# A change to a kernel

A Trainium2 kernel in Tile. Each change is traced through the code before it is run; then its result is given, and at the end why.

## The inputs

From the reference program:

~~~python
kernel_name = 'mk_gnn_resnorm_d2_gnn_r32_04fd47'
~~~

The reference program's inputs, by name, type and shape:

~~~text
x: float32 [3125, 128]
src: int32 [100000]
dst: int32 [100000]
edge_attr_16: float32 [100000, 16]
edge_type_4: int32 [100000]
L0_gnn_W: float32 [128, 128]
L0_gnn_b: float32 [128]
L1_gnn_rel_emb: float32 [4, 8]
L1_gnn_W_l: float32 [4, 128, 512]
L1_gnn_b_l: float32 [4, 512]
L1_gnn_W_r: float32 [4, 128, 512]
L1_gnn_b_r: float32 [4, 512]
L1_gnn_W_e: float32 [4, 24, 512]
L1_gnn_att: float32 [4, 4, 128]
L1_gnn_bias: float32 [4, 128]
L1_gnn_gate: float32 [4]
L1_gnn_g1: float32 [128]
L1_gnn_bt1: float32 [128]
L1_gnn_g2: float32 [128]
L1_gnn_bt2: float32 [128]
L1_gnn_Wf1: float32 [128, 256]
L1_gnn_bf1: float32 [256]
L1_gnn_Wf2: float32 [256, 128]
L1_gnn_bf2: float32 [128]
~~~

## The kernel

This version passes the check below. Parts that the changes do not touch are left out, as marked.

~~~python
from contextlib import ExitStack
import concourse.bass as bass
import concourse.tile as tile
from concourse import mybir
from concourse.bass import ds
from concourse.masks import make_identity
from concourse._compat import with_exitstack
F32 = mybir.dt.float32
I32 = mybir.dt.int32
U16 = mybir.dt.uint16
BF16 = mybir.dt.bfloat16
AF = mybir.ActivationFunctionType
OP = mybir.AluOpType
AX = mybir.AxisListType
ENG = mybir.EngineType
PSUM = bass.MemoryType.PSUM
DRAM = bass.MemoryType.DRAM
P = 128
N = 3125
E = 100000
F = 128
R = 4
H = 4
HC = H * F
DE = 16
DR = 8
NB = P - DE
NBLK = -(-N // NB)
# ... lines 29 to 33 left out
NT = (E + NK * (P - 1)) // P
NTC = -(-NT // P)
PW = 2 + DE
TW = HC + H
BIG = 1.0e30
EPS = 1.0e-5
SLOPE = 0.2
# ... lines 41 to 43 left out
def general(ctx: ExitStack, tc: tile.TileContext, a, out):
    nc = tc.nc
    NLAST = N - (NBLK - 1) * NB
    consts = ctx.enter_context(tc.tile_pool(name="consts", bufs=1))
    dram = ctx.enter_context(tc.tile_pool(name="dram", bufs=1, space=DRAM))
    sorted_d = dram.tile([P * NT, PW], F32, name="sorted_d")
    acc0_d = dram.tile([NT + 1, NB, F + 1], F32, name="acc0_d")
    h_d = dram.tile([NBLK * NB, F], F32, name="h_d")
    tab_d = dram.tile([NK, P, TW], F32, name="tab_d")
    acc1_d = dram.tile([NT + 1, NB, TW], F32, name="acc1_d")
    def bcast(src, n, parts):
        return bass.AP(tensor=src.tensor, offset=src.offset, ap=[[0, parts], [1, n]])
    ident = consts.tile([P, P], F32, name="ident")
# ... lines 57 to 60 left out
    ones = consts.tile([P, P], F32, name="ones")
# ... lines 62 to 69 left out
    with tc.tile_pool(name="srt", bufs=1) as srt, tc.tile_pool(name="srt2", bufs=3) as srt2, \
            tc.tile_pool(name="srtp", bufs=1, space=PSUM) as srtp:
# ... lines 72 to 100 left out
        nc.vector.scalar_tensor_tensor(key_b, blk, float(R), typ_i, op0=OP.mult, op1=OP.add)
# ... lines 102 to 168 left out
        for keep, of in ((keep0, blk_i), (keep1, key_f)):
# ... lines 170 to 196 left out
    edges = ctx.enter_context(tc.tile_pool(name="edges", bufs=1))
    sp = edges.tile([P, NT, PW], F32, name="sp")
    nc.sync.dma_start(sp, sorted_d.rearrange("(p t) w -> p t w", p=P))
    def src_of(t):
        return bass.IndirectOffsetOnAxis(ap=sp[:, t, 0:1].bitcast(I32), axis=0)
    h_all = edges.tile([NB, NBLK, F], F32, name="h_all")
    with tc.tile_pool(name="l0c", bufs=1) as l0c, tc.tile_pool(name="l0", bufs=4) as l0, \
            tc.tile_pool(name="l0p", bufs=4, space=PSUM) as l0p:
# ... lines 205 to 210 left out
        z0 = l0c.tile([NB, TW], F32, name="z0")
# ... lines 212 to 214 left out
        accp = l0.tile([NB, F + 1], F32, name="acc0")
# ... lines 216 to 223 left out
            ps = l0p.tile([NB, F + 1], F32, name="ps0")
            nc.tensor.matmul(ps, s, g, start=True, stop=True)
            acc = l0.tile([NB, F + 1], F32, name="acc0")
# ... lines 227 to 237 left out
        st = pool.tile([NB, 6], F32, name="bst", bufs=3)
        nc.vector.bn_stats(st, x)
        nc.vector.bn_aggr(mv, st)
    with tc.tile_pool(name="m0c", bufs=1) as m0c, tc.tile_pool(name="m0", bufs=3) as m0, \
            tc.tile_pool(name="m0p", bufs=2, space=PSUM) as m0p:
        w0 = m0c.tile([F, F], F32, name="w0")
        nc.sync.dma_start(w0, a["L0_gnn_W"])
        b0 = m0c.tile([NB, F], F32, name="b0")
        nc.sync.dma_start(b0, bcast(a["L0_gnn_b"], F, NB))
        r_all = m0c.tile([NB, NBLK, F], F32, name="r_all")
        mv = m0c.tile([NB, NBLK, 2], F32, name="mv0")
        for b in range(NBLK):
            n = NB if b < NBLK - 1 else NLAST
            xb = m0.tile([NB, F], F32, name="xb")
# ... lines 252 to 261 left out
            mean = m0.tile([NB, F], F32, name="mean")
# ... lines 263 to 282 left out
    l1c = ctx.enter_context(tc.tile_pool(name="l1c", bufs=1))
    wl = l1c.tile([F, R, TW], F32, name="wl")
    att = l1c.tile([P, R, HC], F32, name="att")
# ... lines 286 to 289 left out
    with tc.tile_pool(name="tbc", bufs=1) as tbc, tc.tile_pool(name="tb", bufs=2) as tb, \
            tc.tile_pool(name="tbp", bufs=2, space=PSUM) as tbp:
        wr = tbc.tile([F, R, TW], F32, name="wr")
        nc.scalar.dma_start(wr[:, :, :HC], a["L1_gnn_W_r"].rearrange("r f h -> f r h"))
        we = tbc.tile([DE, R, TW], F32, name="we")
        nc.scalar.dma_start(we[:, :, :HC], a["L1_gnn_W_e"][:, 0:DE, :].rearrange("r d h -> d r h"))
        cw = tbc.tile([DR + 2, R, HC], F32, name="cw")
# ... lines 297 to 299 left out
        cr = tbc.tile([DR + 2, R], F32, name="cr")
# ... lines 301 to 303 left out
        cb = tbc.tile([NB, R, TW], F32, name="cb")
        for r in range(R):
            cp = tbp.tile([NB, HC], F32, name="xp")
# ... lines 307 to 309 left out
        def with_att(w, n):
            for r in range(R):
                tmp = tb.tile([P, HC], F32, name="tmp")
# ... lines 313 to 322 left out
        for b in range(NBLK):
            htp = tbp.tile([F, NB], F32, name="htp")
            nc.tensor.transpose(htp, h_all[:, b], ident[:NB, :NB])
            ht = tb.tile([F, NB], F32, name="ht")
            nc.scalar.activation(ht, htp, AF.Copy)
            row = tb.tile([NB, R, TW], F32, name="row")
            xa = tbp.tile([NB, R, H], F32, name="xa")
            for r in range(R):
                xp = tbp.tile([NB, HC], F32, name="xp")
# ... lines 332 to 336 left out
    with tc.tile_pool(name="at", bufs=3) as at, tc.tile_pool(name="atp", bufs=1, space=PSUM) as atp:
# ... lines 338 to 340 left out
        mp = at.tile([NB, H], F32, name="m", bufs=6)
        nc.vector.memset(mp, -BIG)
        chain = {"acc": accp, "m": mp}
        def stage_a(t):
            d = T[t] = {}
            d["hs"] = at.tile([P, F], F32, name="hs", bufs=9)
            nc.gpsimd.indirect_dma_start(
                out=d["hs"], out_offset=None, in_=h_d,
                in_offset=src_of(t))
# ... lines 350 to 384 left out
        def stage_d(t):
# ... lines 386 to 389 left out
            tm = at.tile([NB, H], F32, name="tm")
# ... lines 391 to 394 left out
            me = at.tile([NB, H], F32, name="meff")
# ... lines 396 to 438 left out
    with tc.tile_pool(name="fc", bufs=1) as fc, tc.tile_pool(name="fw", bufs=1) as fw, \
            tc.tile_pool(name="fp", bufs=2, space=PSUM) as fp:
# ... lines 441 to 472 left out
        for b in range(NBLK):
# ... lines 474 to 507 left out
            tmp = fw.tile([NB, F], F32, name="tmp")
# ... lines 509 to 513 left out
        for b in range(NBLK):
# ... lines 515 to 518 left out
            tp = fp.tile([F, NB], F32, name="hm")
# ... lines 520 to 556 left out
WW = 16
UQ, UP = 80, 152
WA = 32
WQ = 64
TT = 784
TR = 112
TC = TT // TR
GT = 8
NGR = TT // GT
NQ = TT // 4
NP = 3200
NB2 = NP // P
NPW = NP + WQ
XW = HC + H
RW = 4 * P + 2
LO = -1.0e28
class Ordered:
    def __init__(self, tc, engine):
        self.tc, self.engine, self.last = tc, engine, None
    def __getattr__(self, name):
        f = getattr(self.engine, name)
        def issue(*args, **kw):
            ins = f(*args, **kw)
            if self.last is not None:
                self.tc.add_manual_dep(ins.ins, self.last,
                                       mybir.DependencyInfo(mybir.DependencyClass.NoSync, mybir.DependencyReason.DATA),
                                       reason="order of issue")
            self.last = ins.ins.name
# ... lines 585 to 591 stand in the diff
@with_exitstack
def gnn_kernel(ctx: ExitStack, tc: tile.TileContext, a, out):
    nc = tc.nc
    fp_ = ctx.enter_context(tc.tile_pool(name="flag", bufs=1))
    flag = fp_.tile([1, 1], I32, name="flag")
    windows(tc, a, out, flag)
    v = nc.values_load(flag[0:1, 0:1], min_val=0, max_val=1,
                       skip_runtime_bounds_check_because="a comparison's result")
    with tc.If(v > 0):
        general(tc, a, out)
@with_exitstack
def windows(ctx: ExitStack, tc: tile.TileContext, a, out, flag):
    nc = tc.nc
    cst = ctx.enter_context(tc.tile_pool(name="cst", bufs=1))
    dram = ctx.enter_context(tc.tile_pool(name="fdram", bufs=1, space=DRAM))
    S = {}
    seg_d = S["seg_d"] = dram.tile([TT, P], BF16, name="seg_d")
    rm_d = S["rm_d"] = dram.tile([TT, RW], BF16, name="rm_d")
    fl_d = dram.tile([3, TT], F32, name="fl_d")
    eam_d = dram.tile([NQ, P, 512], F32, name="eam_d")
    xl_d = dram.tile([NP * R, XW], F32, name="xl_d")
    xr_d = dram.tile([NP * R * 2, HC], F32, name="xr_d")
    h_d = dram.tile([NB2, P, F], F32, name="fh_d")
    ident = cst.tile([P, P], F32, name="f_ident")
    loc_e = cst.tile([P, TT], BF16, name="loc_e")
    xli_e = S["xli_e"] = cst.tile([P, TT], I32, name="xli_e")
    typ_e = cst.tile([P, TT], BF16, name="typ_e")
    d0_i = S["d0_i"] = cst.tile([1, TT], I32, name="d0_i")
# ... lines 620 to 622 left out
    iw = cst.tile([P, P], F32, name="iw")
    pid = cst.tile([P, 1], I32, name="pid")
    ir = cst.tile([P, R], F32, name="ir")
    attw = cst.tile([P, H, 2, WA], F32, name="attw")
    vw = cst.tile([P, 2, WA], F32, name="vw")
    tng = cst.tile([P, TT, R], BF16, name="tng")
    rv = cst.tile([P, NQ], F32, name="rv")
    weh = cst.tile([P, HC], F32R, name="weh")
    wel = cst.tile([P, HC], F32R, name="wel")
    make_identity(nc, ident)
    nc.gpsimd.iota(iw, pattern=[[1, P]], base=0, channel_multiplier=0, allow_small_or_imprecise_dtypes=True)
    nc.gpsimd.iota(pid, pattern=[[0, 1]], base=0, channel_multiplier=1)
    nc.gpsimd.iota(ir, pattern=[[1, R]], base=0, channel_multiplier=0, allow_small_or_imprecise_dtypes=True)
    def bcast(src, n, parts):
        return bass.AP(tensor=src.tensor, offset=src.offset, ap=[[0, parts], [1, n]])
    def of_tile(t, col):
        return bass.IndirectOffsetOnAxis(ap=col[:, t:t + 1], axis=0)
    xr_n = xr_d.rearrange("(n k) c -> n k c", k=2 * R)
    def node(t, eng):
        return nc.values_load(d0_i[0:1, t:t + 1], engines=[eng], min_val=0, max_val=N - 1,
                              skip_runtime_bounds_check_because="a node's number")
    def onehot8(pool, g, w, ve=nc.vector):
        o = pool.tile([P, GT, w], F32, name="oh")
        ve.tensor_tensor(o, loc_e[:, g * GT:(g + 1) * GT].unsqueeze(2).to_broadcast([P, GT, w]),
                         iw[:, :w].unsqueeze(1).to_broadcast([P, GT, w]), op=OP.is_equal)
        return o
    def ints(pool, name, op, v, op2=None, v2=None):
        t = pool.tile([P, 1], I32, name=name)
        nc.vector.tensor_scalar(t, pid, v, v2, op0=op, op1=op2) if op2 else \
            nc.vector.tensor_scalar(t, pid, v, None, op0=op)
        f = pool.tile([P, 1], F32, name=name + "f")
        nc.vector.tensor_copy(f, t)
        return f
# ... lines 656 to 665 stand in the diff
            def rows(name, key, pad, eng):
                t = pr.tile([TR, TC, P], I32, name=name)
                nc.vector.memset(t[:, TC - 1], pad)
                v = a[key]
                eng.dma_start(t[:, :TC - 1], v[0:n0].rearrange("(c p e) -> p c e", p=TR, e=P))
                eng.dma_start(t[:full, TC - 1], v[n0:n0 + full * P].rearrange("(p e) -> p e", e=P))
                eng.dma_start(t[full:full + 1, TC - 1, :E - n0 - full * P],
                              v[n0 + full * P:E].rearrange("(o e) -> o e", o=1))
                return t
            def floats(name, t):
                f = pr.tile([TR, TC, P], F32, name=name)
                nc.vector.tensor_copy(f, t)
                return f
            def to_e(dst_t, f):
                for c0, c1 in ((0, 4), (4, TC)):
                    tp = prp.tile([P, 4, TR], F32, name="tp")
                    for c in range(c0, c1):
                        nc.tensor.transpose(tp[:, c - c0], f[:, c], ident[:TR, :TR])
                    nc.vector.tensor_copy(dst_t[:, c0 * TR:c1 * TR].rearrange("p (c t) -> p c t", t=TR),
                                          tp[:, :c1 - c0])
# ... lines 686 to 695 stand in the diff
            ones = pr.tile([P, 1], F32, name="ones")
            nc.vector.memset(ones, 1.0)
# ... lines 698 to 704 stand in the diff
            for i, e in enumerate((0, P - 1)):
                fp_ = prp.tile([TC, TR], F32, name="fp_")
                nc.tensor.transpose(fp_, dst[:, :, e], ident[:TR, :TR])
                nc.vector.tensor_copy(fl[:, i], fp_)
            ti = pr.tile([TC, TR], F32, name="ti")
            nc.gpsimd.iota(ti, pattern=[[1, TR]], base=0, channel_multiplier=TR,
                           allow_small_or_imprecise_dtypes=True)
            w0 = fl[:, 2]
            nc.vector.tensor_copy(w0, fl[:, 0])
            kd = pr.tile([TC, 2, TR], F32, name="kd")
            for k, t1 in ((2, 4 * UP), (4, 4 * UQ)):
                v0 = w0.rearrange("c (a k) -> c a k", k=k)
                df, mk = (kd[:, i].rearrange("c (a k) -> c a k", k=k) for i in range(2))
                nc.vector.tensor_scalar(kd[:, 1], ti, float(t1), None, op0=OP.is_lt)
                nc.vector.tensor_tensor(df, v0[:, :, 0:1].to_broadcast([TC, TR // k, k]), v0, op=OP.subtract)
                nc.vector.tensor_mul(df, df, mk)
                nc.vector.tensor_add(w0, w0, kd[:, 0])
            nc.sync.dma_start(fl_d.rearrange("i (c p) -> c i p", p=TR), fl)
            rfl = pr.tile([16, 3, TT], F32, name="rfl")
            nc.sync.dma_start(rfl.rearrange("p i t -> p (i t)"),
                              bass.AP(tensor=fl_d.tensor, offset=fl_d.offset, ap=[[0, 16], [1, 3 * TT]]))
            rF, rL, rB = (rfl[:, i] for i in range(3))
            wt = prp.tile([TR, TC], F32, name="fp_")
            nc.tensor.transpose(wt, w0, ident[:TC, :TC])
            loc = pr.tile([TR, TC, P], F32, name="loc")
            nc.vector.tensor_tensor(loc, dst, wt.unsqueeze(2).to_broadcast([TR, TC, P]), op=OP.subtract)
            to_e(loc_e, loc)
            lastt = E // P
# ... lines 733 to 739 left out
            tm = l0c.tile([P, TT, R], BF16, name="tmr")
            nc.vector.tensor_tensor(tm, typ_e.unsqueeze(2).to_broadcast([P, TT, R]),
                                    ir.unsqueeze(1).to_broadcast([P, TT, R]), op=OP.is_equal)
            seg = pr.tile([TR, TC, P], BF16, name="seg")
            nc.vector.scalar_tensor_tensor(seg, loc, float(R), typ, op0=OP.mult, op1=OP.add)
            nc.sync.dma_start(seg_d.rearrange("(c p) e -> p c e", p=TR), seg)
            rm = pr.tile([TR, TC, RW], BF16, name="rm")
            b, k, f, l = (rm[:, :, o:o + P] for o in (0, P + 2, 2 * P + 2, 3 * P + 2))
            nc.vector.memset(k[:, :, 0:1], 0.0)
            nc.vector.tensor_tensor(k[:, :, 1:], dst[:, :, 1:], dst[:, :, :P - 1], op=OP.is_equal)
            nc.vector.tensor_scalar(b, k, 1.0, BIG, op0=OP.subtract, op1=OP.mult)
            nc.vector.memset(rm[:, :, P:P + 2], -BIG)
            nsr = pr.tile([TR, TC], F32, name="nsr")
            nc.vector.tensor_tensor(nsr, dst[:, :, 0], dst[:, :, P - 1], op=OP.not_equal)
            nc.vector.tensor_tensor(src, dst, dst[:, :, 0:1].to_broadcast([TR, TC, P]), op=OP.is_equal)
            nc.vector.tensor_tensor(f, src, nsr.unsqueeze(2).to_broadcast([TR, TC, P]), op=OP.mult)
            nc.vector.tensor_tensor(l, dst, dst[:, :, P - 1:].to_broadcast([TR, TC, P]), op=OP.is_equal)
            nc.sync.dma_start(rm_d.rearrange("(c p) x -> p c x", p=TR), rm)
            nc.vector.tensor_tensor(src[:, :, 1:], dst[:, :, 1:], dst[:, :, :P - 1], op=OP.is_lt)
            nc.vector.tensor_reduce(bad[:TR, 0:1], src[:, :, 1:], AX.XY, OP.add)
            sj = pr.tile([1, TT], F32, name="sj")
            def count(j, n):
                nc.vector.tensor_reduce(bad[0:1, j:j + 1], sj[:, :n], AX.X, OP.add)
            rF4, rL4 = (x[0:1].rearrange("p (u i) -> p u i", i=4) for x in (rF, rL))
            for j, (w, x, y) in enumerate((
                    (W, rF[0:1], rL[0:1]), (WQ - WW + 1, rF4[:, :, 0], rF4[:, :, 3]),
                    (WW, rF4[:, :UQ, 0], rL4[:, :UQ, 3]), (WW, rF[0:1, 4 * UQ:4 * UP:2], rL[0:1, 4 * UQ + 1:4 * UP:2]))):
                n = x.shape[1]
                nc.vector.scalar_tensor_tensor(sj[:, :n], x, float(w - 1), y, op0=OP.add, op1=OP.is_lt)
                count(1 + j, n)
            nc.vector.tensor_tensor(sj[:, :TT - 1], rF[0:1, 1:], rL[0:1, :TT - 1], op=OP.is_lt)
# ... lines 771 to 778 stand in the diff
            nc.vector.tensor_reduce(bs, bp, AX.X, OP.add)
            nc.vector.tensor_scalar(flag, bs, 0.0, None, op0=OP.is_gt)
            lk = pr.tile([16, TT, 2], F32, name="lk")
            nc.vector.memset(lk[:, 0, 0:1], 0.0)
            nc.vector.tensor_tensor(lk[:, 1:, 0], rF[:, 1:], rL[:, :TT - 1], op=OP.is_equal)
            nc.vector.tensor_tensor(lk[:, :, 1], rF, rL, op=OP.is_equal)
            lkf = lk.rearrange("p t i -> p (t i)")
            nc.vector.tensor_scalar(tb[:, :2 * TT], lkf, 1.0, BIG, op0=OP.subtract, op1=OP.mult)
            nc.vector.memset(tb[:, 2 * TT:], -BIG)
            nc.vector.tensor_copy(tk, lkf)
            nsv = ns2.rearrange("p (t i) -> p t i", i=2)
            nc.vector.memset(nsv[:, :, 1], 1.0)
# ... lines 791 to 1008 stand in the diff
            tc.tile_pool(name="atp", bufs=1, space=PSUM) as atp:
        p64, p16 = ints(ac, "p64", OP.logical_shift_right, 1), ints(ac, "p16", OP.bitwise_and, 15)
        p4, pi = ints(ac, "p4", OP.bitwise_and, 3), ints(ac, "pi", OP.logical_shift_right, 5)
        pu = ints(ac, "pu", OP.logical_shift_right, 2, OP.bitwise_and, 4)
        ph = ints(ac, "ph", OP.logical_shift_right, 2, OP.bitwise_and, 3)
        pq = ac.tile([P, 1], F32, name="pq")
        nc.vector.tensor_add(pq, pi, pu)
        pqh = ac.tile([P, 1], F32, name="pqh")
        nc.vector.scalar_tensor_tensor(pqh, pq, float(H), ph, op0=OP.mult, op1=OP.add)
        def sel(name, n, f):
            t = ac.tile([P, n], F32, name=name)
            nc.vector.tensor_scalar(t, iw[:, :n], f, None, op0=OP.is_equal)
            return t
        hrsel, qm, rsum, rsel = sel("hrsel", 16, p16), sel("qm", GT, pq), sel("rsum", 32, pqh), sel("rsel", R, p4)
        tps = atp.tile([16, P], F32, name="row", bufs=2)
        nc.tensor.transpose(tps, hrsel, ident)
# ... lines 1025 to 1027 left out
        nc.scalar.dma_start(gw, bcast(a["L1_gnn_gate"], R, P))
        gs = ac.tile([P, 2], F32, name="gs")
        nc.vector.tensor_reduce(gs[:, 0:1], gw, AX.X, OP.max)
        nc.vector.tensor_scalar(gw, gw, gs[:, 0:1], None, op0=OP.subtract)
        nc.scalar.activation(gw, gw, AF.Exp)
        nc.vector.tensor_reduce(gs[:, 1:2], gw, AX.X, OP.add)
        nc.vector.reciprocal(gs[:, 1:2], gs[:, 1:2])
# ... lines 1035 to 1040 left out
        RG, EG = 3, 2 * GT
# ... lines 1042 to 1049 left out
        Q, G = {}, {}
        pe, ve, act, pool, sp = (Ordered(tc, e) for e in (nc.tensor, nc.vector, nc.scalar, nc.gpsimd, nc.sync))
# ... lines 1052 to 1054 left out
        def load_rows(u):
# ... lines 1056 to 1058 left out
            d["sg"] = at.tile([P, 512], BF16, name="sg", bufs=3)
            sv = S["seg_d"][u * 4:u * 4 + 4, :]
            sp.dma_start(d["sg"], bass.AP(tensor=sv.tensor, offset=sv.offset, ap=[[0, P], [1, 512]]))
            if u % 2 == 0:
                g = G[u // 2] = {}
                g["rm"] = at.tile([P, RW], BF16, name="rm", bufs=5)
                rv_ = S["rm_d"][u * 4:u * 4 + 8, :]
# ... lines 1066 to 1076 left out
        def load(u):
            d = Q[u]
            d["xl"] = at.tile([P, 4, XW], F32, name="xl", bufs=10)
            for i in range(4):
                pool.indirect_dma_start(out=d["xl"][:, i], out_offset=None, in_=xl_d,
                                        in_offset=of_tile(u * 4 + i, S["xli_e"]))
        def onehots(u):
            d = Q[u]
            d["oh"] = at.tile([P, 512], F32R, name="oht", bufs=2)
            ve.tensor_scalar(d["oh"], d["sg"], p64, None, op0=OP.is_equal)
# ... lines 1087 to 1160 left out
        def ends_p(g):
            d = G[g]
            d["xp"] = atp.tile([16, GT, 4], F32, name="sm_p")
            pe.matmul(d["xp"], hrsel, d["x"], start=True, stop=True)
        def ends(g):
            xp = G[g]["xp"]
# ... lines 1167 to 1172 left out
        def joint(g):
            c0, n = g * 2 * GT, min(WJ, 2 * TT - g * 2 * GT)
            k0 = g % RG * EG
# ... lines 1176 to 1230 left out
        def joined4(g):
            d = G[g]
            wp = d["wp"]
            oh = onehot8(at, g, WA, ve)
# ... lines 1235 to 1245 left out
        def spread(u):
            d = Q[u]
            d["ohq"] = at.tile([P, P], F32, name="ohq")
            ve.tensor_scalar(d["ohq"], iw, rv[:, u:u + 1], None, op0=OP.is_equal)
# ... lines 1250 to 1253 left out
        def add_sums_p(u):
            d = Q[u]
            d["fo"] = atp.tile([P, P], F32, name="fo")
            pe.matmul(d["fo"], d["ags"], d["ohq"], start=True, stop=True)
        def add_sums(u):
            fo = Q.pop(u)["fo"]
# ... lines 1260 to 1306 left out
    with tc.tile_pool(name="fc", bufs=1) as fc, tc.tile_pool(name="fw", bufs=3) as fw, \
            tc.tile_pool(name="fp", bufs=2, space=PSUM) as fp:
# ... lines 1309 to 1336 left out
        def stats(mv, x):
            st = fw.tile([P, 6], F32, name="fst")
            nc.vector.bn_stats(st, x)
            nc.vector.bn_aggr(mv, st)
# ... lines 1341 to 1351 left out
            tmp = fw.tile([P, F], F32, name="tmp")
# ... lines 1353 to 1417 left out
~~~

## The check

Each version is built for the chip and then run in the instruction-level simulator with its race detector on. The run must end, and the outputs must be finite and agree with the reference within bounds. A version can fail by a data race, a semaphore race, a deadlock, NaN or inf, wrong values, a read of memory that it has not written, or a refusal by the build. The simulator fills memory that was never written with NaN and refuses most reads of bytes that still belong to an earlier tile. Tile gives a tile its slot at its first write; tiles of one tag take their slots in the order in which the code first writes them, while other ready work may be reordered; a deadlock over slots is found when the kernel is built.

## Change 1, to the kernel above

~~~diff
--- before.py
+++ after.py
@@ -585,7 +585,7 @@
             return ins
         return issue
 def behind(b):
-    return min(NGR, -(-int(TT * (P * (b + 1) / N) ** 0.5 + 6) // GT))
+    return min(NQ, -(-int(TT * (P * (b + 1) / N) ** 0.5 + 6) // 4))
 def windows_of(u):
     k = 4 if u < UQ else 2 if u < UP else 1
     return [(i, k) for i in range(0, 4, k)]
@@ -656,10 +656,12 @@
     with tc.tile_pool(name="l0c", bufs=1) as l0c:
         acc0 = l0c.tile([P, 2, NPW], F32, name="acc0")
         src_e = l0c.tile([P, TT], I32, name="src_e")
-        xgs = {}
+        XG = 24
+        xg = l0c.tile([P, XG, F + 1], F32, name="xg")
+        nc.vector.memset(xg[:, :, F:], 1.0)
+        pool = Ordered(tc, nc.gpsimd)
         def gather(t):
-            xgs[t] = l0c.tile([P, F], F32, name="xg", bufs=24)
-            nc.gpsimd.indirect_dma_start(out=xgs[t], out_offset=None, in_=a["x"], in_offset=of_tile(t, src_e))
+            pool.indirect_dma_start(out=xg[:, t % XG, :F], out_offset=None, in_=a["x"], in_offset=of_tile(t, src_e))
         with tc.tile_pool(name="pr", bufs=1) as pr, tc.tile_pool(name="prp", bufs=2, space=PSUM) as prp:
             n0 = (TC - 1) * TR * P
             full = (E - n0) // P
@@ -686,10 +688,10 @@
             srci = rows("srci", "src", 0, nc.scalar)
             dsti = rows("dsti", "dst", N - 1, nc.sync)
             typi = rows("typi", "edge_type_4", R, nc.scalar)
-            thr = pr.tile([1, NGR], F32, name="thr")
+            thr = pr.tile([1, NQ], F32, name="thr")
             nc.vector.memset(thr, 0.0)
             for b in range(NB2):
-                if behind(b) < NGR:
+                if behind(b) < NQ:
                     nc.vector.memset(thr[:, behind(b):behind(b) + 1], float(P * (b + 1)))
             bad = pr.tile([P, 8], F32, name="bad")
             nc.vector.memset(bad, 0.0)
@@ -698,7 +700,7 @@
             nc.vector.memset(acc0, 0.0)
             src = floats("src", srci)
             to_e(src_e, src)
-            for t in range(16):
+            for t in range(XG):
                 gather(t)
             dst = floats("dst", dsti)
             fl = pr.tile([TC, 3, TR], F32, name="fl")
@@ -771,8 +773,8 @@
             count(5, TT - 1)
             nc.vector.tensor_tensor(sj[:, :NGR - 2], rF[0:1, 2 * GT::GT], rL[0:1, GT - 1:TT - 2 * GT:GT], op=OP.is_le)
             count(6, NGR - 2)
-            nc.vector.tensor_tensor(sj[:, :NGR], rF[0:1, ::GT], thr, op=OP.is_lt)
-            count(7, NGR)
+            nc.vector.tensor_tensor(sj[:, :NQ], rF4[:, :, 0], thr, op=OP.is_lt)
+            count(7, NQ)
             bp = prp.tile([1, 8], F32, name="bp", bufs=1)
             nc.tensor.matmul(bp, ones, bad, start=True, stop=True)
             bs = pr.tile([1, 1], F32, name="bs")
@@ -791,218 +793,271 @@
             nc.vector.tensor_scalar(nsv[:, :, 0], lk[:, :, 1], -1.0, 1.0, op0=OP.mult, op1=OP.add)
         with tc.tile_pool(name="m0c", bufs=1) as m0c, tc.tile_pool(name="l0", bufs=2) as l0, \
                 tc.tile_pool(name="l0e", bufs=1) as l0e, tc.tile_pool(name="m0", bufs=2) as m0, \
-                tc.tile_pool(name="l0p", bufs=2, space=PSUM) as l0p, \
+                tc.tile_pool(name="l0p", bufs=1, space=PSUM) as l0p, \
                 tc.tile_pool(name="m0p", bufs=1, space=PSUM) as m0p:
-            ones = l0e.tile([P, P], F32, name="fones")
-            nc.vector.memset(ones, 1.0)
+            pe, ve, act, sp = (Ordered(tc, e) for e in (nc.tensor, nc.vector, nc.scalar, nc.sync))
+            one = l0e.tile([1, 1], F32, name="one")
+            nc.vector.memset(one, 1.0)
+            jobs = {}
+            def at_step(s, eng, f):
+                jobs.setdefault((s, eng), []).append(f)
             def bank():
                 return l0p.tile([P, 4, P], F32, name="mp")
-            def edge_weights():
-                we = l0e.tile([P, HC], F32, name="fwe")
-                attr = l0e.tile([P, HC], F32, name="attr")
-                for i in range(2):
-                    for r in range(R):
-                        p0 = r * 2 * DE + i * DE
-                        nc.sync.dma_start(we[p0:p0 + DE], a["L1_gnn_W_e"][r, 0:DE, :])
-                        nc.sync.dma_start(attr[p0:p0 + DE], bcast(a["L1_gnn_att"][r], HC, DE))
-                nc.scalar.activation(weh, we, AF.Copy)
-                nc.vector.tensor_sub(wel, we, weh.bitcast(F32))
-                nc.vector.tensor_mul(attr, attr, we)
-                v2 = l0e.tile([P, H], F32, name="v2")
-                nc.vector.tensor_reduce(v2, attr.rearrange("p (h c) -> p h c", h=H), AX.X, OP.add)
-                nc.vector.tensor_scalar(v2, v2, SLOPE, None, op0=OP.mult)
-                arow = l0e.tile([R * H, F], F32, name="arow")
-                nc.sync.dma_start(arow, a["L1_gnn_att"].rearrange("r h c -> (r h) c"))
-                atp_ = bank()[:, 0, :R * H]
-                nc.tensor.transpose(atp_, arow, ident[:R * H, :R * H])
-                nc.vector.memset(attw, 0.0)
-                nc.vector.memset(vw, 0.0)
-                for i in range(2):
-                    nc.vector.tensor_copy(vw[:, i, 16 * i:16 * i + 16].rearrange("p (h r) -> p h r", r=R),
-                                          v2.unsqueeze(2).to_broadcast([P, H, R]))
-                    for h in range(H):
-                        nc.vector.tensor_scalar(attw[:, h, i, 16 * i + 4 * h:16 * i + 4 * h + 4],
-                                                atp_.rearrange("p (r h) -> p h r", r=R)[:, h], 1.0 - SLOPE, None,
-                                                op0=OP.mult)
-            def places():
-                fb = l0e.tile([P, TT], F32, name="fb")
-                nc.sync.dma_start(fb, bcast(fl_d[2:3, :], TT, P))
-                fbv = fb.rearrange("p (u i) -> p u i", i=4)
-                p5, p31 = ints(l0e, "p5", OP.logical_shift_right, 5), ints(l0e, "p31", OP.bitwise_and, 31)
-                i4 = l0e.tile([P, 4], F32, name="i4")
-                nc.vector.tensor_scalar(i4, iw[:, :4], p5, None, op0=OP.is_equal)
-                nc.vector.tensor_scalar(rv, fbv[:, :, 0], -1.0, p31, op0=OP.mult, op1=OP.add)
-                for i in range(4):
-                    nc.vector.scalar_tensor_tensor(rv, fbv[:, :, i], i4[:, i:i + 1], rv, op0=OP.mult, op1=OP.add)
-            def rows_of_sources():
-                nc.vector.tensor_scalar_min(xli_e, typ_e, float(R - 1))
-                nc.vector.scalar_tensor_tensor(xli_e, src_e, R, xli_e, op0=OP.mult, op1=OP.add)
-                nc.vector.tensor_scalar(tng, tm, 1.0, BIG, op0=OP.subtract, op1=OP.mult)
+            we, attr = (m0.tile([P, HC], F32, name="xf") for _ in range(2))
+            arow = l0e.tile([R * H, F], F32, name="arow")
+            fb = l0e.tile([P, TT], F32, name="fb")
             w0 = m0c.tile([F, F], F32, name="w0")
             b0 = m0c.tile([P, F], F32, name="b0")
             wl = m0c.tile([F, R, XW], F32, name="wl")
             wr = m0c.tile([F, R, HC], F32, name="wr")
             cl = m0c.tile([P, R, XW], F32, name="cl")
             cb = m0c.tile([P, R, HC], F32, name="cb")
-            def table_weights():
-                nc.sync.dma_start(w0, a["L0_gnn_W"])
-                nc.sync.dma_start(b0, bcast(a["L0_gnn_b"], F, P))
-                nc.sync.dma_start(wl[:, :, :HC], a["L1_gnn_W_l"].rearrange("r f h -> f r h"))
-                nc.sync.dma_start(wr, a["L1_gnn_W_r"].rearrange("r f h -> f r h"))
-                nc.sync.dma_start(cl[:, :, :HC], bass.AP(tensor=a["L1_gnn_b_l"].tensor, offset=a["L1_gnn_b_l"].offset,
-                                                         ap=[[0, P], [HC, R], [1, HC]]))
-                cr = l0e.tile([DR + 1, R], F32, name="cr")
-                nc.vector.memset(cr, 1.0)
+            cr = l0e.tile([DR + 1, R], F32, name="cr")
+            nc.vector.memset(cr, 1.0)
+            def load_edge_weights():
+                for i in range(2):
+                    for r in range(R):
+                        p0 = r * 2 * DE + i * DE
+                        sp.dma_start(we[p0:p0 + DE], a["L1_gnn_W_e"][r, 0:DE, :])
+                        sp.dma_start(attr[p0:p0 + DE], bcast(a["L1_gnn_att"][r], HC, DE))
+                sp.dma_start(arow, a["L1_gnn_att"].rearrange("r h c -> (r h) c"))
+                sp.dma_start(fb, bcast(fl_d[2:3, :], TT, P))
+            def load_table_weights():
+                sp.dma_start(w0, a["L0_gnn_W"])
+                sp.dma_start(b0, bcast(a["L0_gnn_b"], F, P))
+                sp.dma_start(wl[:, :, :HC], a["L1_gnn_W_l"].rearrange("r f h -> f r h"))
+                sp.dma_start(wr, a["L1_gnn_W_r"].rearrange("r f h -> f r h"))
+                sp.dma_start(cl[:, :, :HC], bass.AP(tensor=a["L1_gnn_b_l"].tensor, offset=a["L1_gnn_b_l"].offset,
+                                                    ap=[[0, P], [HC, R], [1, HC]]))
                 with nc.allow_non_contiguous_dma(reason="32 values"):
-                    nc.sync.dma_start(cr[0:DR, :], a["L1_gnn_rel_emb"].rearrange("r d -> d r"))
-                for r in range(R):
-                    at_ = l0e.tile([P, HC], F32, name="att")
-                    nc.sync.dma_start(at_, bcast(a["L1_gnn_att"][r], HC, P))
-                    nc.vector.tensor_scalar(at_, at_, SLOPE, None, op0=OP.mult)
-                    for w in (wl, cl):
-                        tmp = l0e.tile([P, HC], F32, name="tmp")
-                        nc.vector.tensor_mul(tmp, w[:, r, :HC], at_)
-                        nc.vector.tensor_reduce(w[:, r, HC:XW], tmp.rearrange("p (h c) -> p h c", h=H), AX.X, OP.add)
-                    cw = l0e.tile([DR + 1, HC], F32, name="cw")
-                    nc.sync.dma_start(cw[0:DR], a["L1_gnn_W_e"][r, DE:DE + DR, :])
-                    nc.sync.dma_start(cw[DR:DR + 1], bcast(a["L1_gnn_b_r"][r], HC, 1))
+                    sp.dma_start(cr[0:DR, :], a["L1_gnn_rel_emb"].rearrange("r d -> d r"))
+            def edge_weights():
+                act.activation(weh, we, AF.Copy)
+                ve.tensor_sub(wel, we, weh.bitcast(F32))
+                ve.tensor_mul(attr, attr, we)
+                v2 = l0e.tile([P, H], F32, name="v2")
+                ve.tensor_reduce(v2, attr.rearrange("p (h c) -> p h c", h=H), AX.X, OP.add)
+                ve.tensor_scalar(v2, v2, SLOPE, None, op0=OP.mult)
+                atp_ = bank()[:, 0, :R * H]
+                pe.transpose(atp_, arow, ident[:R * H, :R * H])
+                ve.memset(attw, 0.0)
+                ve.memset(vw, 0.0)
+                for i in range(2):
+                    ve.tensor_copy(vw[:, i, 16 * i:16 * i + 16].rearrange("p (h r) -> p h r", r=R),
+                                   v2.unsqueeze(2).to_broadcast([P, H, R]))
+                    for h in range(H):
+                        ve.tensor_scalar(attw[:, h, i, 16 * i + 4 * h:16 * i + 4 * h + 4],
+                                         atp_.rearrange("p (r h) -> p h r", r=R)[:, h], 1.0 - SLOPE, None, op0=OP.mult)
+            def places():
+                fbv = fb.rearrange("p (u i) -> p u i", i=4)
+                i4 = l0e.tile([P, 4], F32, name="i4")
+                ve.tensor_scalar(i4, iw[:, :4], p5, None, op0=OP.is_equal)
+                ve.tensor_scalar(rv, fbv[:, :, 0], -1.0, p31, op0=OP.mult, op1=OP.add)
+                for i in range(4):
+                    ve.scalar_tensor_tensor(rv, fbv[:, :, i], i4[:, i:i + 1], rv, op0=OP.mult, op1=OP.add)
+            def rows_of_sources():
+                ve.tensor_scalar_min(xli_e, typ_e, float(R - 1))
+                ve.scalar_tensor_tensor(xli_e, src_e, R, xli_e, op0=OP.mult, op1=OP.add)
+                ve.tensor_scalar(tng, tm, 1.0, BIG, op0=OP.subtract, op1=OP.mult)
+            def linear_weights(r, w):
+                def f():
+                    at_ = m0.tile([P, HC], F32, name="xf")
+                    sp.dma_start(at_, bcast(a["L1_gnn_att"][r], HC, P))
+                    tmp = m0.tile([P, HC], F32, name="tmp", bufs=1)
+                    ve.tensor_mul(tmp, w[:, r, :HC], at_)
+                    ve.tensor_reduce(w[:, r, HC:XW], tmp.rearrange("p (h c) -> p h c", h=H), AX.X, OP.add)
+                    ve.tensor_scalar(w[:, r, HC:XW], w[:, r, HC:XW], SLOPE, None, op0=OP.mult)
+                return f
+            def constant(r):
+                def f():
+                    cw = m0.tile([P, HC], F32, name="xf")[:DR + 1]
+                    sp.dma_start(cw[0:DR], a["L1_gnn_W_e"][r, DE:DE + DR, :])
+                    sp.dma_start(cw[DR:DR + 1], bcast(a["L1_gnn_b_r"][r], HC, 1))
                     cp = bank().rearrange("p a b -> p (a b)")
-                    nc.tensor.matmul(cp, cr[:, r:r + 1].to_broadcast([DR + 1, P]), cw, start=True, stop=True)
-                    nc.scalar.activation(cb[:, r], cp, AF.Copy)
-            def chunk(c):
-                rows = l0.tile([TR, P * DE], F32, name="earow", bufs=1)
+                    pe.matmul(cp, cr[:, r:r + 1].to_broadcast([DR + 1, P]), cw, start=True, stop=True)
+                    act.activation(cb[:, r], cp, AF.Copy)
+                return f
+            p5, p31 = ints(l0e, "p5", OP.logical_shift_right, 5), ints(l0e, "p31", OP.bitwise_and, 31)
+            load_edge_weights()
+            load_table_weights()
+            for i, f in enumerate([places, edge_weights, rows_of_sources] +
+                                  [linear_weights(r, w) for r in range(R) for w in (wl, cl)] +
+                                  [constant(r) for r in range(R)]):
+                at_step(4 + i, "ve", f)
+            ees, erows = {}, {}
+            def load_chunk(c):
+                rows = erows[c] = l0e.tile([TR, P * DE], F32, name="earow")
                 v = a["edge_attr_16"].rearrange("e d -> (e d)")
                 w = P * DE
                 o = c * TR * w
                 full = min(TR, (E * DE - o) // w)
                 if full < TR:
-                    nc.vector.memset(rows, 0.0)
-                nc.sync.dma_start(rows[:full], v[o:o + full * w].rearrange("(p x) -> p x", x=w))
+                    ve.memset(rows, 0.0)
+                sp.dma_start(rows[:full], v[o:o + full * w].rearrange("(p x) -> p x", x=w))
                 if full < TR:
                     rest = E * DE - o - full * w
-                    nc.sync.dma_start(rows[full:full + 1, :rest],
-                                      v[o + full * w:E * DE].rearrange("(q x) -> q x", q=1))
-                rv = rows.rearrange("p (e d) -> p d e", d=DE)
-                ee = l0.tile([P, TR, 2, DE], F32, name="ee")
+                    sp.dma_start(rows[full:full + 1, :rest],
+                                 v[o + full * w:E * DE].rearrange("(q x) -> q x", q=1))
+            def turn_chunk(c, k0):
+                if k0 == 0:
+                    ees[c] = l0.tile([P, TR, 2, DE], F32, name="ee")
+                rv_, ee = erows[c].rearrange("p (e d) -> p d e", d=DE), ees[c]
+                tp = bank()[:, :, :TR]
+                for k in range(4):
+                    pe.transpose(tp[:, k], rv_[:, k0 + k], ident[:TR, :TR])
+                hi = ee[:, :, 0, k0:k0 + 4]
+                tv = tp.rearrange("p k t -> p t k")
+                act.activation(hi.bitcast(F32R), tv, AF.Copy)
+                ve.tensor_sub(ee[:, :, 1, k0:k0 + 4], tv, hi)
+            QC = TR // 4
+            load_chunk(0)
+            for k0 in range(0, DE, 4):
+                turn_chunk(0, k0)
+            for c in range(1, TC):
+                at_step(QC * (c - 1) + 3, "sp", lambda c=c: load_chunk(c))
                 for k0 in range(0, DE, 4):
-                    tp = bank()[:, :, :TR]
-                    for k in range(4):
-                        nc.tensor.transpose(tp[:, k], rv[:, k0 + k], ident[:TR, :TR])
-                    hi = ee[:, :, 0, k0:k0 + 4]
-                    tv = tp.rearrange("p k t -> p t k")
-                    nc.scalar.activation(hi.bitcast(F32R), tv, AF.Copy)
-                    nc.vector.tensor_sub(ee[:, :, 1, k0:k0 + 4], tv, hi)
-                return ee
-            def masked(u, ee):
-                i0 = u * 4 % TR
-                m = l0.tile([P, 4, R, 2 * DE], F32, name="em", bufs=4)
-                ev = ee[:, i0:i0 + 4].rearrange("p t s d -> p t (s d)")
-                nc.vector.tensor_tensor(m, ev.unsqueeze(2).to_broadcast([P, 4, R, 2 * DE]),
-                                        tm[:, u * 4:u * 4 + 4].unsqueeze(3).to_broadcast([P, 4, R, 2 * DE]),
-                                        op=OP.mult)
-                return m
-            def turned(u, m):
-                mp = bank()
+                    at_step(QC * c - 9 + k0 // 2, "ve", lambda c=c, k0=k0: turn_chunk(c, k0))
+            X = {}
+            def onehot4(u):
+                o = X["oh", u] = l0.tile([P, 4, WA], F32, name="oh")
+                ve.tensor_tensor(o, loc_e[:, 4 * u:4 * u + 4].unsqueeze(2).to_broadcast([P, 4, WA]),
+                                 iw[:, :WA].unsqueeze(1).to_broadcast([P, 4, WA]), op=OP.is_equal)
+            def masked(u):
+                c, i0 = u // QC, u * 4 % TR
+                m = X["em", u] = l0.tile([P, 4, R, 2 * DE], F32, name="em", bufs=3)
+                ev = ees[c][:, i0:i0 + 4].rearrange("p t s d -> p t (s d)")
+                ve.tensor_tensor(m, ev.unsqueeze(2).to_broadcast([P, 4, R, 2 * DE]),
+                                 tm[:, u * 4:u * 4 + 4].unsqueeze(3).to_broadcast([P, 4, R, 2 * DE]), op=OP.mult)
+            def turned(u):
+                mp, m = bank(), X.pop(("em", u))
                 for q in range(4):
-                    nc.tensor.transpose(mp[:, q], m[:, q].rearrange("p r x -> p (r x)"), ident)
-                em = l0.tile([P, 4, P], F32R, name="emt", bufs=3)
-                nc.scalar.activation(em, mp, AF.Copy)
-                nc.sync.dma_start(eam_d[u], em.bitcast(F32).rearrange("p q e -> p (q e)"))
-            xl_v = xl_d.rearrange("(b p r) w -> b p r w", p=P, r=R)
+                    pe.transpose(mp[:, q], m[:, q].rearrange("p r x -> p (r x)"), ident)
+                em = X["emt", u] = l0.tile([P, 4, P], F32R, name="emt", bufs=4)
+                act.activation(em, mp, AF.Copy)
+            def keep(u):
+                sp.dma_start(eam_d[u], X.pop(("emt", u)).bitcast(F32).rearrange("p q e -> p (q e)"))
+            def sums0(u):
+                o = X.pop(("oh", u))
+                sg = l0p.tile([P, F + 1], F32, name="sg")
+                for i in range(4):
+                    t = 4 * u + i
+                    pe.matmul(sg[i * WA:(i + 1) * WA], o[:, i], xg[:, t % XG], start=True, stop=True)
+                    if t + XG < TT:
+                        gather(t + XG)
+                g = X["sgs", u] = l0.tile([P, F + 1], F32, name="sgs")
+                act.activation(g, sg, AF.Copy)
+            def spread0(u):
+                q = X["ohq", u] = l0.tile([P, WQ], F32, name="ohq")
+                ve.tensor_scalar(q, iw[:, :WQ], rv[:, u:u + 1], None, op0=OP.is_equal)
+            def out0(u):
+                g, q = X.pop(("sgs", u)), X.pop(("ohq", u))
+                fo = X["fo", u] = l0p.tile([P, 2, WQ], F32, name="fo")
+                pe.matmul(fo[:, 0], g[:, :F], q, start=True, stop=True)
+                pe.matmul(fo[:, 1], g[:, F:].to_broadcast([P, P]), q, start=True, stop=True)
+            def add0(u):
+                n = node(4 * u, ENG.DVE)
+                ve.tensor_tensor(acc0[:, :, ds(n, WQ)], acc0[:, :, ds(n, WQ)], X.pop(("fo", u)), op=OP.add)
+            xl_v = xl_d.rearrange("(b p r) w -> b p (r w)", p=P, r=R)
             xr_v = xr_d.rearrange("(b p r s) w -> b p r (s w)", p=P, r=R, s=2)
-            def block(b):
+            def block(b, s):
                 n = min(P, N - b * P)
-                bs = slice(b * P, (b + 1) * P)
-                xb = m0.tile([P, F], F32, name="xb")
-                if n < P:
-                    nc.vector.memset(xb, 0.0)
-                nc.scalar.dma_start(xb[:n], a["x"][b * P:b * P + n, :])
-                me = m0.tile([P, 2, P], F32, name="me")
-                nc.vector.tensor_copy(me, acc0[:, :, bs])
-                mw = m0p.tile([P, F + 1], F32, name="mw")
-                nc.tensor.matmul(mw[:, :F], me[:, 0], w0, start=True, stop=True)
-                nc.tensor.matmul(mw[:, F:], me[0:1, 1], ones[0:1, 0:1], start=True, stop=True)
-                dg = m0.tile([P, 1], F32, name="dg")
-                nc.vector.tensor_scalar_max(dg, mw[:, F:], 1.0)
-                nc.vector.reciprocal(dg, dg)
-                z = m0.tile([P, F], F32, name="z0")
-                nc.vector.scalar_tensor_tensor(z, mw[:, :F], dg, b0, op0=OP.mult, op1=OP.add)
-                ng = m0.tile([P, F], F32, name="ng")
-                nc.vector.tensor_scalar_min(ng, z, 0.0)
-                nc.scalar.activation(ng, ng, AF.Exp)
-                nc.vector.tensor_scalar(z, z, 0.0, -1.0, op0=OP.max, op1=OP.add)
-                nc.vector.tensor_add(z, z, xb)
-                nc.vector.tensor_add(z, z, ng)
-                st = m0.tile([P, 6], F32, name="bst")
-                nc.vector.bn_stats(st, z)
-                mv = m0.tile([P, 2], F32, name="mv")
-                nc.vector.bn_aggr(mv, st)
-                nc.vector.tensor_scalar(mv[:, 1:2], mv[:, 1:2], EPS, None, op0=OP.add)
-                nc.scalar.activation(mv[:, 1:2], mv[:, 1:2], AF.Sqrt)
-                nc.vector.reciprocal(mv[:, 1:2], mv[:, 1:2])
-                y = m0.tile([P, F], F32, name="y0")
-                nc.vector.tensor_scalar(y, z, mv[:, 0:1], mv[:, 1:2], op0=OP.subtract, op1=OP.mult)
-                nc.scalar.dma_start(h_d[b], y)
-                htp = m0p.tile([P, F], F32, name="mw")
-                nc.tensor.transpose(htp, y, ident)
-                ht = m0.tile([P, F], F32, name="ht")
-                nc.scalar.activation(ht, htp, AF.Copy)
-                xa = m0p.tile([P, R, H], F32, name="mw")
+                d = {}
+                def new(name, shape, bufs=3, dt=F32):
+                    d[name] = m0.tile(shape, dt, name=name, bufs=bufs)
+                    return d[name]
+                def take():
+                    xb = new("xb", [P, F])
+                    if n < P:
+                        ve.memset(xb, 0.0)
+                    sp.dma_start(xb[:n], a["x"][b * P:b * P + n, :])
+                    ve.tensor_copy(new("me", [P, 2, P], 2), acc0[:, :, b * P:(b + 1) * P])
+                def mean():
+                    mw = m0p.tile([P, F + 1], F32, name="mw")
+                    pe.matmul(mw[:, :F], d["me"][:, 0], w0, start=True, stop=True)
+                    pe.matmul(mw[:, F:], d["me"][0:1, 1], one, start=True, stop=True)
+                    dg = new("dg", [P, 1])
+                    ve.tensor_scalar_max(dg, mw[:, F:], 1.0)
+                    ve.reciprocal(dg, dg)
+                    z = new("z0", [P, F])
+                    ve.scalar_tensor_tensor(z, mw[:, :F], dg, b0, op0=OP.mult, op1=OP.add)
+                    ve.tensor_scalar_min(new("ng", [P, F]), z, 0.0)
+                    ve.tensor_scalar(z, z, 0.0, -1.0, op0=OP.max, op1=OP.add)
+                    ve.tensor_add(z, z, d["xb"])
+                def stats():
+                    z = d["z0"]
+                    ve.tensor_add(z, z, d["ng"])
+                    st = m0.tile([P, 6], F32, name="bst")
+                    ve.bn_stats(st, z)
+                    mv = new("mv", [P, 2])
+                    ve.bn_aggr(mv, st)
+                    ve.tensor_scalar(mv[:, 1:2], mv[:, 1:2], EPS, None, op0=OP.add)
+                def scaled():
+                    mv = d["mv"]
+                    ve.reciprocal(mv[:, 1:2], mv[:, 1:2])
+                    ve.tensor_scalar(new("y0", [P, F]), d["z0"], mv[:, 0:1], mv[:, 1:2],
+                                     op0=OP.subtract, op1=OP.mult)
+                def turn():
+                    sp.dma_start(h_d[b], d["y0"])
+                    htp = m0p.tile([P, F], F32, name="mw")
+                    pe.transpose(htp, d["y0"], ident)
+                    act.activation(new("ht", [P, F]), htp, AF.Copy)
+                def lin():
+                    xa = m0p.tile([P, R, H], F32, name="mw")
+                    for r in range(R):
+                        pe.matmul(xa[:, r], d["ht"], wl[:, r, HC:], start=True, stop=True)
+                    ve.tensor_add(new("xlr", [P, R, XW], 2)[:, :, HC:], xa, cl[:, :, HC:])
+                def table(r):
+                    xp = m0p.tile([P, HC], F32, name="xp", bufs=4)
+                    pe.matmul(xp, d["ht"], wl[:, r, :HC], start=True, stop=True)
+                    xq = m0p.tile([P, HC], F32, name="xp", bufs=4)
+                    pe.matmul(xq, d["ht"], wr[:, r], start=True, stop=True)
+                    ve.tensor_add(d["xlr"][:, r, :HC], xp, cl[:, r, :HC])
+                    d["xf", r] = m0.tile([P, HC], F32, name="xf")
+                    ve.tensor_add(d["xf", r], xq, cb[:, r])
+                    d["xh", r] = m0.tile([P, 2, HC], F32R, name="xh")
+                    act.activation(d["xh", r][:, 0], d["xf", r], AF.Copy)
+                def half(r):
+                    xh = d["xh", r]
+                    ve.tensor_sub(xh[:, 1], d["xf", r], xh[:, 0].bitcast(F32))
+                    sp.dma_start(xr_v[b][:, r], xh.bitcast(F32).rearrange("p s w -> p (s w)"))
+                at_step(s, "ve", take)
+                at_step(s + 1, "ve", mean)
+                at_step(s + 2, "act", lambda: act.activation(d["ng"], d["ng"], AF.Exp))
+                at_step(s + 3, "ve", stats)
+                at_step(s + 4, "act", lambda: act.activation(d["mv"][:, 1:2], d["mv"][:, 1:2], AF.Sqrt))
+                at_step(s + 5, "ve", scaled)
+                at_step(s + 6, "ve", turn)
+                at_step(s + 7, "ve", lin)
                 for r in range(R):
-                    nc.tensor.matmul(xa[:, r], ht, wl[:, r, HC:], start=True, stop=True)
-                for r in range(R):
-                    xl = m0.tile([P, XW], F32, name="xlr", bufs=3)
-                    xp = m0p.tile([P, HC], F32, name="xp", bufs=3)
-                    nc.tensor.matmul(xp, ht, wl[:, r, :HC], start=True, stop=True)
-                    nc.vector.tensor_add(xl[:, :HC], xp, cl[:, r, :HC])
-                    nc.vector.tensor_add(xl[:, HC:], xa[:, r], cl[:, r, HC:])
-                    nc.sync.dma_start(xl_v[b][:, r], xl)
-                    xq = m0p.tile([P, HC], F32, name="xp", bufs=3)
-                    nc.tensor.matmul(xq, ht, wr[:, r], start=True, stop=True)
-                    xf = m0.tile([P, HC], F32, name="xf")
-                    xh = m0.tile([P, 2, HC], F32R, name="xh", bufs=3)
-                    nc.vector.tensor_add(xf, xq, cb[:, r])
-                    nc.scalar.activation(xh[:, 0], xf, AF.Copy)
-                    nc.vector.tensor_sub(xh[:, 1], xf, xh[:, 0].bitcast(F32))
-                    nc.scalar.dma_start(xr_v[b][:, r], xh.bitcast(F32).rearrange("p s w -> p (s w)"))
-            CG = TR // GT
-            extra = {1: edge_weights, 3: table_weights, 5: places, 6: rows_of_sources}
-            ees, ms, late = {0: chunk(0)}, {}, {}
-            for g in range(NGR + 1):
-                if g < NGR:
-                    if g % CG == CG // 2 and g // CG + 1 < TC:
-                        ees[g // CG + 1] = chunk(g // CG + 1)
-                    oh = onehot8(l0, g, WW)
-                    for u in (2 * g, 2 * g + 1):
-                        ms[u] = masked(u, ees[g // CG])
-                    ps = l0p.tile([P, 2, GT, WW], F32, name="ps0")
-                    wins = [(4 * j + i, k) for j in range(2) for i, k in windows_of(2 * g)]
-                    k = wins[0][1]
-                    for i in range(k):
-                        nc.tensor.matmul(ps[:, 1, ::k], ones, oh[:, i::k], start=(i == 0), stop=(i == k - 1))
-                    for q0, k in wins:
-                        for q in range(q0, q0 + k):
-                            t = g * GT + q
-                            if t not in xgs:
-                                gather(t)
-                            nc.tensor.matmul(ps[:, 0, q0], xgs.pop(t), oh[:, q], start=(q == q0), stop=(q == q0 + k - 1))
-                            if q % 4 == 0 and g > 0:
-                                u = 2 * (g - 1) + q // 4
-                                turned(u, ms.pop(u))
-                else:
-                    for u in sorted(ms):
-                        turned(u, ms[u])
-                if g in extra:
-                    extra[g]()
-                if g > 0:
-                    for q, k in late["wins"]:
-                        d = node((g - 1) * GT + q, ENG.DVE)
-                        nc.vector.tensor_tensor(acc0[:, :, ds(d, WW)], acc0[:, :, ds(d, WW)], late["ps"][:, :, q],
-                                                op=OP.add)
-                    for b in range(NB2):
-                        if behind(b) == g:
-                            block(b)
-                late["ps"], late["wins"] = ps, wins
+                    at_step(s + 7 + r, "ve", lambda r=r: table(r))
+                    at_step(s + 8 + r, "half", lambda r=r: half(r))
+                at_step(s + 12, "sp", lambda: sp.dma_start(xl_v[b], d["xlr"].rearrange("p r w -> p (r w)")))
+            for b in range(NB2):
+                block(b, behind(b) + 1)
+            onehot4(0)
+            masked(0)
+            last = max(s for s, _ in jobs)
+            for s in range(last + 1):
+                for e in ("sp", "half"):
+                    for f in jobs.pop((s, e), []):
+                        f()
+                if s < NQ:
+                    turned(s)
+                if 0 < s <= NQ:
+                    keep(s - 1)
+                    out0(s - 1)
+                if s + 1 < NQ:
+                    onehot4(s + 1)
+                    masked(s + 1)
+                for e in ("ve", "act"):
+                    for f in jobs.pop((s, e), []):
+                        f()
+                if s < NQ:
+                    spread0(s)
+                if 0 < s <= NQ:
+                    add0(s - 1)
+                if s < NQ:
+                    sums0(s)
     acc1 = ctx.enter_context(tc.tile_pool(name="ac1", bufs=1)).tile([P, NPW], F32, name="acc1")
     nc.vector.memset(acc1, 0.0)
     with tc.tile_pool(name="ac", bufs=1) as ac, tc.tile_pool(name="at", bufs=2) as at, \
~~~

### Trace

1. The diff, hunk by hunk.
 - `behind(b)` now counts groups of 4 tiles, capped at `NQ` = 196.
 - The `xgs` dictionary of tiles becomes one tile `xg` [128, 24, 129], column 128 set to 1.0. Gathers go through an `Ordered` pool engine.
 - `thr` grows to `[1, NQ]`, with its memset guarded by `behind(b) < NQ`.
 - `XG` = 24 gathers are issued early instead of 16.
 - The check of `thr` reads `rF4[:, :, 0]` and counts `NQ` values.
 - The layer-0 body becomes a step loop. `at_step` files jobs under (step, engine). PSUM tags are `mp`, `sg`, `fo` (one buffer each), `mw` (one) and `xp` (four). `acc0` is now updated in windows of `WQ` = 64, through `sums0`, `spread0`, `out0` and `add0`.

2. `behind` and `thr`. For b = 0: 784 · (128/3125)^0.5 + 6 is about 164.7, int 164, 164/4 = 41. So `thr[41]` = 128 and block 0 starts at step 42. `add0(u)` runs at step u+1, so adds 0..40 precede `take` at step 42; tile group 41's add comes at step 42 too, after the "ve" jobs. The check requires group 41 to begin at node 128 or later, so that add does not touch block 0's columns. For b = 24, P·25 = 3200 exceeds N, the cap gives 196, and `take` is at step 197, after `add0(195)` at step 196. `rF4` is defined above its use and has 196 groups. This hunk is consistent.

3. `xg` slots. Could a gather overwrite a slot still being read? `sums0(u)` calls `gather(t + XG)` only after the matmul that reads `xg[:, t % XG]`, and slot (t+24) % 24 is the same slot. Tile tracks that write-after-read. The gather writes `:F`, so the ones in column 128 stay. Tiles 0..23 are gathered up front and tile 24 follows tile 0's matmul. Every slot is written before its read.

4. PSUM. One bank each for `mp` (2048 B), `sg` (129·4 = 516 B) and `fo` (512 B), one for `mw`, and four for `xp`: 8 banks of 8, after `prp` has closed. In `sums0` the four matmuls write `sg[i * WA:(i + 1) * WA]`, partitions 0, 32, 64 and 96, each with `start=True`. The Trainium skill's PSUM page states that such a start clears bits only in the quadrants written, so the four do not disturb one another. In `out0` two starting matmuls share a bank at disjoint columns; the second clears bits but leaves data, and neither accumulates further. No loss follows.

5. Window arithmetic. `w0` is set to the group's first node for k = 4 and k = 2. The one-hot is 32 wide. The checks bound the first node of the group's fourth tile by rF + 48 (`WQ - WW + 1` = 49) and each tile's own span by `W` = 12 nodes, so real entries land in columns 0..59 of 64. `rv` holds p31 − w0[4u] + w0[4u+i], the column for partition 32i + p31. `add0` uses `node(4 * u, ...)`, whose `d0_i` writer is in left-out lines. Assuming `d0_i` holds the window starts, the placement agrees, and `acc0` is NP + 64 wide.

6. Who writes `rv` before its first read? It is allocated as `rv = cst.tile([P, NQ], F32, name="rv")`. Its printed writers are the two statements in `places`: `ve.tensor_scalar(rv, fbv[:, :, 0], -1.0, p31, ...)` and the `scalar_tensor_tensor` updates. The new reader in this phase is `spread0`: `ve.tensor_scalar(q, iw[:, :WQ], rv[:, u:u + 1], None, op0=OP.is_equal)`.

 When does `places` run? The list is `[places, edge_weights, rows_of_sources] + ...`, filed with `at_step(4 + i, "ve", f)`. With i = 0 it runs at s = 4. It is not called directly; only `load_edge_weights()` and `load_table_weights()` are called before the loop. `load_edge_weights` fills `fb`, not `rv`.

7. The loop by hand.
 - s = 0: the "sp" and "half" lists are empty. `turned(0)`. `keep` and `out0` are skipped. `onehot4(1)`, `masked(1)`. The lists (0, "ve") and (0, "act") are empty, since the earliest "ve" job is at step 4. Then `if s < NQ: spread0(s)` reads `rv[:, 0:1]`. Nothing has written it.
 - s = 1, 2, 3: `spread0` reads columns 1, 2 and 3, again unwritten. Step 3 adds only `load_chunk(1)`.
 - s = 4: the "ve" list runs `places`, which writes all 196 columns, and then `spread0(4)` reads a valid column.

 Could the scheduler move `places` ahead? `ve` is an `Ordered` wrapper that chains each VectorE instruction behind the previous one, so the program order holds on that engine. The reads come first in the code as well, so Tile would see `places` as a later writer and order it after them.

8. Was `rv` perhaps covered in the removed code? The old code also wrote it in `places`, at g = 5, but its layer 0 added through `late["wins"]` and `node(...)` and never read `rv`. Its printed readers are in the attention phase. The change adds an early reader without moving the writer ahead of it. The left-out lines lie in other parts of the kernel, and `places` begins by overwriting `rv`, so nothing printed suggests an earlier initialiser.

9. Consequence if the read went through. The bytes are NaN, `is_equal` against them yields zeros, `ohq` for groups 0..3 is all zero, and `out0` gives zero. Tiles 0..15 would drop out of `acc0`, making the first nodes' means and degrees wrong. That is a second face of the same fault, met later than the read itself.

10. Remaining places. `we` and `attr` take both `xf` slots and free them in `edge_weights` at step 5, before `linear_weights` begins at step 7. `ees[0]` is made before `masked(0)`. `p5` and `p31` are computed before the loop. Chunk 1 is loaded at step 3 and turned at steps 19, 21, 23 and 25, and first masked for u = 28 at step 27. `xlr` has a matching `[P, R, XW]` view in `xl_v`. None of these shows a fault. The full SBUF total cannot be formed from the printed lines.

11. Weighing. The unwritten `rv` columns at steps 0 to 3 are read on every schedule, by the first instruction of `spread0`. The wrong sums only follow from it. The forecast is that this version fails by reading memory that was never written.

Verdict before the run: it reads memory that it has not written, or goes out of bounds (chance of passing: 3 in 100).

### Result

The version read memory that it had not written, or went out of bounds.

~~~text
RuntimeError: Attempt to read data for sbuf tensor rv_85 (id: 21) accessed memory that's uninitialized
~~~

## Trying a fix

Steps 6 and 7 of the trace found this: the message's `rv_85` is the tile `rv`, read by `spread0(0)` to `spread0(3)`, while `places` is filed at step 4. Filing `places` alone at step 0 puts it in the "ve" jobs run just before `spread0(0)`.

~~~diff
--- before.py
+++ after.py
@@ -884,5 +884,5 @@
                                   [linear_weights(r, w) for r in range(R) for w in (wl, cl)] +
                                   [constant(r) for r in range(R)]):
-                at_step(4 + i, "ve", f)
+                at_step(4 + i if i else 0, "ve", f)
             ees, erows = {}, {}
             def load_chunk(c):
~~~

`places` now writes all 196 columns of `rv` before any `spread0`. Its inputs `fb`, `iw`, `p5` and `p31` precede the loop, and every other job keeps its step, so no tile or byte is added. The wait for `fb` makes no cycle, since its load precedes the chunk loads on the same chain. The remaining risk is a later fault that the early stop hid, such as the two last blocks, both filed from step 197. Chance of passing: 83 in 100.

The patched version passed the check.

The run confirms that `rv` is written before `spread0` reads it and that no further fault shows in the check; the patched version was not run on a chip. This cures the fault and keeps the change. It gives up the four steps' head start of the `fb` load: the `ve` chain now waits for that load at step 0. A direct `places()` after `load_table_weights()` is another place to mend.

## Why change 1 failed

The deciding rule comes from the check: a VectorE read of bytes that were never written is refused. Before the change `places` was late as well (`extra[5]`, at g = 5 in groups of 8 tiles), but layer 0 never read its result; the printed readers ran in the attention phase.

On a chip (not run) the comparison would use whatever bytes lie in the tile, so by the code the sums of groups 0 to 3 could be dropped or added at wrong columns of `acc0`.

The trace in hindsight. Steps 6 and 7 decided it, and they hold. Three sentences are wrong as worded. Step 6 says that only `load_edge_weights()` and `load_table_weights()` are called before the loop; `load_chunk(0)`, `turn_chunk(0, k0)`, `onehot4(0)` and `masked(0)` are called there too, and none of them writes `rv`. Step 10 gives `xl_v` a `[P, R, XW]` view; the new code flattens it to `p (r w)`, which the rearranged `xlr` matches. Step 8 says that the left-out lines lie in other parts of the kernel; lines 733 to 739 stand in `windows`, between the allocation of `rv` and its first read. Step 9's "The bytes are NaN" describes the simulator's fill; what a chip would hold there was not run.

Step 5 rested on left-out lines for `d0_i`; the patched version's passing outputs agree with its assumption. Step 8's search for an earlier initialiser covered printed lines only, and the message settles that none ran. The space total left open in step 10 is settled for this build, since the failure came at a read in the run.

To carry over. When setup functions are spread over the steps of a software pipeline, compare the place at which each table's writer runs, by step and by the order within the step, with the first place that reads what it writes, especially where a table formerly used only in a later phase gains an earlier reader.
